# A change to a kernel

A Trainium2 kernel in Tile for eight cores. Each change is traced through the code before it is run; then its result is given, and at the end why.

## The reference

~~~python
import numpy as np
import jax
import jax.numpy as jnp
def _softmax(x, axis=-1):
    return jax.nn.softmax(x, axis=axis)
def _gelu(x):
    return jax.nn.gelu(x, approximate=True)
def _silu(x):
    return jax.nn.silu(x)
def _sigmoid(x):
    return jax.nn.sigmoid(x)
def _layernorm(x, axis=-1, eps=1e-05):
    m = jnp.mean(x, axis=axis, keepdims=True)
    v = jnp.var(x, axis=axis, keepdims=True)
    return (x - m) / jnp.sqrt(v + eps)
def _scatter_add(tgt, idx, src, axis=0):
    return tgt.at[idx].add(src)
def _segment_sum(src, seg, n):
    return jax.ops.segment_sum(src, seg, n)
kernel_name = 'mk_flamingo_gated_d1_seqx_r4_7b8cae'
def setup_float32(seed: int=0):
    np.random.seed(seed)
    _w = jnp.asarray
    def _rec_inputs():
        import jax
        import jax.numpy as jnp
        _rk = jax.random.key(0)
        x = 7.22e-05 + 1 * jax.random.normal(jax.random.fold_in(_rk, 1), (4, 512, 512), jnp.float32)
        _lenS = 512 - jax.random.randint(jax.random.fold_in(_rk, 7), (4,), 0, max(1, 512 // 4) + 1, jnp.int32)
        _lenS2 = 512 - jax.random.randint(jax.random.fold_in(_rk, 8), (4,), 0, max(1, 512 // 4) + 1, jnp.int32)
        _ctx_1024P = jax.random.normal(jax.random.fold_in(_rk, 11), (4, 16, 256), jnp.float32)
        _ctx_1024c = jax.random.dirichlet(jax.random.fold_in(_rk, 511), 0.3 * jnp.ones((16,), jnp.float32), (4, 512))
        _ctx_1024t = jnp.einsum('bsk,bkd->bsd', _ctx_1024c, _ctx_1024P)
        _ctx_1024t = _ctx_1024t * jax.lax.rsqrt(jnp.mean(jnp.square(_ctx_1024t)) + 1e-12) * 0.953939
        ctx_1024 = 2.81802e-05 + 1.00001 * (_ctx_1024t + 0.3 * jax.random.normal(jax.random.fold_in(_rk, 611), (4, 512, 256), jnp.float32))
        _g = jax.random.normal(jax.random.fold_in(_rk, 9001), (2, 1), jnp.float32)
        _g = jnp.sign(_g) * jnp.maximum(jnp.abs(_g), 1.0) + (_g == 0) * 1.0
        g_xattn = _g[0]
        g_ffn = _g[1]
        return (x, ctx_1024, g_xattn, g_ffn)
    x, ctx_1024, g_xattn, g_ffn = _rec_inputs()
    def _L0_xattn_setup():
        import jax, jax.numpy as jnp
        import numpy as np
        key = jax.random.key(0)
        ks = jax.random.split(key, 6)
        B, L, N, C, D = (8, 128, 512, 256, 128)
        return {'teacher_logits': jax.random.normal(ks[0], (B, L, N), dtype=jnp.float32), 'teacher_features': jax.random.normal(ks[1], (B, N, C), dtype=jnp.float32), 'Wq': jax.random.normal(ks[2], (D, C), dtype=jnp.float32) * (1.0 / np.sqrt(C)), 'bq': jnp.zeros((D,), dtype=jnp.float32), 'Wk': jax.random.normal(ks[3], (D, C), dtype=jnp.float32) * (1.0 / np.sqrt(C)), 'bk': jnp.zeros((D,), dtype=jnp.float32)}
    _L0_xattn_all = _L0_xattn_setup()
    _L0_xattn_in = {k: v for k, v in _L0_xattn_all.items() if k in ('Wq', 'bq', 'Wk', 'bk')}
    del _L0_xattn_all
    def _L0_ffn_setup():
        import jax, jax.numpy as jnp
        import numpy as np
        D_IN = 512
        D_OUT = 512
        EPS = 1e-05
        key = jax.random.key(0)
        k_x, k_w = jax.random.split(key)
        x = jax.random.normal(k_x, (8, 512, D_IN), dtype=jnp.float32)
        weight = jax.random.normal(k_w, (D_OUT, D_IN), dtype=jnp.float32)
        gamma = jnp.ones((D_OUT,), dtype=jnp.float32)
        beta = jnp.zeros((D_OUT,), dtype=jnp.float32)
        ln_weight = jnp.ones((D_IN,), dtype=jnp.float32)
        ln_bias = jnp.zeros((D_IN,), dtype=jnp.float32)
        return {'x': x, 'weight': weight, 'gamma': gamma, 'beta': beta, 'ln_weight': ln_weight, 'ln_bias': ln_bias}
    _L0_ffn_all = _L0_ffn_setup()
    _L0_ffn_in = {k: v for k, v in _L0_ffn_all.items() if k in ('weight', 'gamma', 'beta', 'ln_weight', 'ln_bias')}
    del _L0_ffn_all
    return {'x': x, 'ctx_1024': ctx_1024, 'g_xattn': g_xattn, 'g_ffn': g_ffn, 'L0_xattn_Wq': _L0_xattn_in['Wq'], 'L0_xattn_bq': _L0_xattn_in['bq'], 'L0_xattn_Wk': _L0_xattn_in['Wk'], 'L0_xattn_bk': _L0_xattn_in['bk'], 'L0_ffn_weight': _L0_ffn_in['weight'], 'L0_ffn_gamma': _L0_ffn_in['gamma'], 'L0_ffn_beta': _L0_ffn_in['beta'], 'L0_ffn_ln_weight': _L0_ffn_in['ln_weight'], 'L0_ffn_ln_bias': _L0_ffn_in['ln_bias']}
def reference_float32(x, ctx_1024, g_xattn, g_ffn, L0_xattn_Wq, L0_xattn_bq, L0_xattn_Wk, L0_xattn_bk, L0_ffn_weight, L0_ffn_gamma, L0_ffn_beta, L0_ffn_ln_weight, L0_ffn_ln_bias):
    import jax
    import jax.numpy as jnp
    def _L0_xattn_ref(teacher_logits, teacher_features, Wq, bq, Wk, bk):
        import jax, jax.numpy as jnp
        import numpy as np
        query = jnp.einsum('bnc,dc->bnd', teacher_features, Wq) + bq
        key = jnp.einsum('bnc,dc->bnd', teacher_features, Wk) + bk
        energy = jnp.einsum('bnd,bmd->bnm', query, key)
        attention = jax.nn.softmax(energy, axis=-1)
        x_m = jnp.einsum('bln,bmn->blm', teacher_logits, attention)
        return x_m
    def _L0_ffn_ref(x, weight, gamma, beta, ln_weight, ln_bias):
        import jax, jax.numpy as jnp
        import numpy as np
        D_IN = 512
        D_OUT = 512
        EPS = 1e-05
        mean = jnp.mean(x, axis=-1, keepdims=True)
        var = jnp.mean(jnp.square(x - mean), axis=-1, keepdims=True)
        xn = (x - mean) * jax.lax.rsqrt(var + EPS) * ln_weight + ln_bias
        quant_w = jnp.sign(weight)
        scale = jnp.max(jnp.abs(weight))
        out = jnp.einsum('bsk,ok->bso', xn, quant_w)
        return out * scale * gamma + beta
    x = x + jnp.tanh(g_xattn[0]) * _L0_xattn_ref(_layernorm(x, axis=-1), ctx_1024, L0_xattn_Wq, L0_xattn_bq, L0_xattn_Wk, L0_xattn_bk)
    x = x + jnp.tanh(g_ffn[0]) * _L0_ffn_ref(_layernorm(x, axis=-1), L0_ffn_weight, L0_ffn_gamma, L0_ffn_beta, L0_ffn_ln_weight, L0_ffn_ln_bias)
    return x
_drawn_inputs = setup_float32
def setup_float32(seed=0):
    import zlib
    import numpy as np
    out = dict(_drawn_inputs(seed))
    spreads = {'L0_xattn_bq': (0.0, 0.1),
     'L0_xattn_bk': (0.0, 0.1),
     'L0_ffn_gamma': (1.0, 0.2),
     'L0_ffn_beta': (0.0, 0.1),
     'L0_ffn_ln_weight': (1.0, 0.2),
     'L0_ffn_ln_bias': (0.0, 0.1)}
    factors = {}
    for name, (base, spread) in spreads.items():
        noise = np.random.default_rng([zlib.crc32(name.encode()), seed]).standard_normal(out[name].shape)
        drawn = base * np.exp(spread * noise) if base else spread * noise
        out[name] = jnp.asarray(drawn.astype(out[name].dtype))
    for name, factor in factors.items():
        out[name] = (out[name] * factor).astype(out[name].dtype)
    return out
def setup_inputs():
    return {k: jnp.asarray(v).astype(jnp.bfloat16) for k, v in setup_float32(0).items()}
def reference(**inputs):
    out = reference_float32(**{k: v.astype(jnp.float32) for k, v in inputs.items()})
    return jax.tree.map(lambda v: v.astype(jnp.bfloat16), out)
~~~

## The kernel

This version passes the check below.

~~~python
from contextlib import ExitStack
import concourse.bass as bass
from concourse import mybir
from concourse.kernels.custom_comms.operand import get_peer_info
from concourse.libnrt import PhysicalAddress
from concourse.replica_groups import logical_to_physical_core_id
F32 = mybir.dt.float32
BF = mybir.dt.bfloat16
ACT = mybir.ActivationFunctionType
ALU = mybir.AluOpType
AX = mybir.AxisListType
ET = mybir.EngineType
P = 128
SMALL = 132
EPS = 1e-5
def input_shard_spec():
    return {
        "x": (("core_a", "core_b"), "hbm", None),
        "ctx_1024": (("core_a", "core_b"), None, None),
        "L0_ffn_weight": (("core_b", "hbm"), None),
        "L0_ffn_gamma": (("core_b", "hbm"),),
    }
def bits(m):
    return bin(m).count("1")
def four(mask, k):
    assert mask == 0xFFFF
    return 0xF << (4 * k)
class Arm:
    def __init__(self, arm):
        self.r = arm.logical % 8
        self.h = self.r % 2
        base = arm.logical - self.r
        self.pas = [PhysicalAddress.from_phys(logical_to_physical_core_id(base + q)) for q in range(8)]
        self.pa = arm.pa
    def to(self, q):
        return get_peer_info(self.pa, self.pas[q])
    def mask(self, src, dst):
        return get_peer_info(self.pas[src], self.pas[dst]).peer_dma_mask
def kernel(tc, ins, outs):
    nc = tc.nc
    x = ins["x"][0]
    ctx = ins["ctx_1024"][0]
    out = outs[0]
    with ExitStack() as es:
        sb = es.enter_context(tc.sbuf_pool(name="sb", bufs=1))
        ps = es.enter_context(tc.psum_pool(name="ps", bufs=1))
        es.enter_context(tc.manual_schedule())
        def pst(tag, shape=None, dt=F32):
            return ps.tile(shape or [P, 512], dt, name=tag, tag=tag, bufs=4 if tag == "pp" else 1)
        def t(shape, dt, name):
            return sb.tile(shape, dt, name=name)
        ctx_sb = t([P, 4, 256], BF, "ctx_sb")
        wq_sb = t([P, 256], BF, "wq_sb")
        wk_sb = t([P, 256], BF, "wk_sb")
        x_sb = t([P, 2, 512], BF, "x_sb")
        w_sb = t([P, 512], BF, "w_sb")
        bq_sb = t([P, 1], BF, "bq_sb")
        gam = t([P, 1], BF, "gam")
        lnr = t([12, P], BF, "lnr")
        lnw = t([P, 256], BF, "lnw")
        crow = t([3, 512], BF, "crow")
        g2 = t([P, 2], BF, "g2")
        nc.scalar.preload_act_table(ACT.Exp)
        zero = t([P, 512], BF, "zero")
        nc.vector.memset(zero[:], 0.0)
        ident = t([P, P], BF, "ident")
        nc.gpsimd.memset(ident[:], 0.0)
        nc.gpsimd.dma_start(out=wk_sb[:], in_=ins["L0_xattn_Wk"][:, :])
        nc.gpsimd.dma_start(out=bq_sb[:], in_=ins["L0_xattn_bq"][:].rearrange("(p o) -> p o", o=1))
        nc.gpsimd.affine_select(
            out=ident[:], in_=ident[:], compare_op=ALU.not_equal, fill=1.0, base=0,
            pattern=[[-1, P]], channel_multiplier=1,
        )
        nc.gpsimd.dma_start(out=g2[:, 1:2], in_=ins["g_ffn"][:].partition_broadcast(P))
        nc.gpsimd.dma_start(out=gam[:], in_=ins["L0_ffn_gamma"][:].rearrange("(p o) -> p o", o=1))
        nc.gpsimd.dma_start(out=g2[:, 0:1], in_=ins["g_xattn"][:].partition_broadcast(P))
        for a in tc.SwitchCoreId([ET.SP], n=128):
            h = Arm(a).h
            hs = (h, 1 - h)
            def load_ctx(s):
                nc.sync.dma_start(
                    out=ctx_sb[:, 2 * s : 2 * s + 2],
                    in_=ctx[hs[s] * 256 : hs[s] * 256 + 256, :].rearrange("(j p) c -> p j c", p=P),
                )
            def load_x(i, s):
                nc.sync.dma_start(
                    out=x_sb[:, i, s * 256 : s * 256 + 256],
                    in_=x[i * P : (i + 1) * P, hs[s] * 256 : hs[s] * 256 + 256],
                )
            load_ctx(0)
            nc.sync.dma_start(out=wq_sb[:], in_=ins["L0_xattn_Wq"][:, :])
            load_ctx(1)
            nc.sync.dma_start(out=w_sb[:], in_=ins["L0_ffn_weight"][:, :])
            load_x(0, 0)
            load_x(0, 1)
            for k, nm in enumerate(("L0_ffn_ln_weight", "L0_ffn_ln_bias")):
                nc.sync.dma_start(out=lnr[4 * k : 4 * k + 4, :], in_=ins[nm][:].rearrange("(c p) -> c p", p=P))
            lnw_half = lambda s: ins["L0_ffn_ln_weight"][hs[s] * 256 : hs[s] * 256 + 256]
            for s in range(2):
                nc.sync.dma_start(
                    out=lnr[8 + 2 * s : 10 + 2 * s, :], in_=lnw_half(s).rearrange("(c p) -> c p", p=P)
                )
            load_x(1, 0)
            load_x(1, 1)
            nc.sync.dma_start(out=lnw[:], in_=lnw_half(1).partition_broadcast(P))
            for s in range(2):
                nc.sync.dma_start(
                    out=crow[2:3, s * 256 : s * 256 + 256],
                    in_=ins["L0_ffn_beta"][hs[s] * 256 : hs[s] * 256 + 256].rearrange("(o c) -> o c", o=1),
                )
        ones_b = t([P, P], BF, "ones_b")
        nc.vector.memset(ones_b[:], 1.0)
        mhalf = t([P, 1], F32, "mhalf")
        nc.vector.memset(mhalf[:], -0.5)
        z3 = t([1, 3], BF, "z3")
        nc.vector.memset(z3[:], 0.0)
        dm3 = t([P, 2, 3], BF, "dm3")
        nc.vector.memset(dm3[:], 0.0)
        slab = t([P, 512], BF, "slab")
        wmax = t([P, 1], BF, "wmax")
        small = t([2, SMALL], BF, "small")
        nc.vector.memset(small[:], 0.0)
        smr = t([2, 4, SMALL], BF, "smr")
        WT = t([P, 4, 512], BF, "WT")
        aown = [t([P, 4, P], BF, f"aown{i}") for i in range(2)]
        aoth = [t([P, 4, P], BF, f"aoth{i}") for i in range(2)]
        mine = [t([P, 512], BF, f"mine{i}") for i in range(2)]
        gath = [[t([P, 2, 512], BF, f"gath{i}_{q}") for q in range(4)] for i in range(2)]
        shared = [WT[:], smr[:], aoth[0][:], aoth[1][:]] + [gath[i][q][:] for i in range(2) for q in range(4)]
        cc = es.enter_context(tc.collective(replica_groups=[list(range(8))], shared_outs=shared, sems=20))
        sW, sM, sA, lS, sO = cc.sems[0], cc.sems[1], cc.sems[2:4], cc.sems[4:6], cc.sems[6:]
        def keep_warm(n, o):
            for _ in range(n):
                nc.tensor.matmul(o, lhsT=zero[:, :P], rhs=zero[:], start=True, stop=True)
        tg = t([P, 2], F32, "tg")
        xs = t([P, 2, 512], BF, "xs")
        xsT = [t([P, 4, P], BF, f"xsT{i}") for i in range(2)]
        st = t([P, 2, 2, 6], F32, "st")
        mv = t([P, 2, 2], F32, "mv")
        rs = t([P, 2], F32, "rs")
        nmean = t([P, 2], F32, "nmean")
        def power(o, var, eps):
            nc.gpsimd.tensor_scalar(out=o, in0=var, scalar1=1.0, scalar2=eps, op0=ALU.mult, op1=ALU.add)
            nc.gpsimd.tensor_tensor(out=o, in0=o, in1=mhalf[:], op=ALU.pow)
        def x_half(i, s):
            nc.vector.bn_stats(st[:, i, s], x_sb[:, i, s * 256 : s * 256 + 256])
        def x_mean(i):
            nc.vector.bn_aggr(mv[:, i], st[:, i])
        def x_rstd(i):
            power(rs[:, i : i + 1], mv[:, i, 1:2], EPS)
            nc.gpsimd.tensor_tensor(out=rs[:, i : i + 1], in0=rs[:, i : i + 1], in1=tg[:, 0:1], op=ALU.mult)
            nc.gpsimd.tensor_scalar(
                out=nmean[:, i : i + 1], in0=mv[:, i, 0:1], scalar1=-1.0, scalar2=0.0, op0=ALU.mult, op1=ALU.add
            )
        def x_scale(i):
            nc.vector.tensor_scalar(
                out=xs[:, i], in0=x_sb[:, i], scalar1=mv[:, i, 0:1], scalar2=rs[:, i : i + 1],
                op0=ALU.subtract, op1=ALU.mult,
            )
        def x_transpose(i, px):
            for c in range(4):
                nc.tensor.transpose(px[:, c, :], xs[:, i, c * P : (c + 1) * P], ident[:])
        def w_max():
            nc.vector.tensor_reduce(out=wmax[:], in_=w_sb[:], axis=AX.X, op=ALU.max, apply_absolute_value=True)
        ctxT = t([P, 2, 4, P], BF, "ctxT")
        def ctx_transposes(s):
            pc = pst("pp", [P, 2, 2, P], BF)
            for c in range(2):
                for j in range(2):
                    nc.tensor.transpose(pc[:, c, j, :], ctx_sb[:, 2 * s + j, c * P : (c + 1) * P], ident[:])
            return pc
        keep_warm(4, pst("mi")[:])
        pc = ctx_transposes(0)
        nc.vector.tensor_copy(ctxT[:, :, 0:2], pc[:])
        M = t([P, 2, 256], BF, "M")
        u = t([P, 2], F32, "u")
        pM = [pst("pp", [P, 256]), pst("pp", [P, 256])]
        for c in range(2):
            nc.tensor.matmul(pM[c][:], lhsT=wq_sb[:, c * P : (c + 1) * P], rhs=wk_sb[:], start=True, stop=True)
        nc.scalar.copy(M[:, 0], pM[0][:])
        nc.vector.tensor_copy(M[:, 1], pM[1][:])
        pc = ctx_transposes(1)
        nc.vector.tensor_copy(ctxT[:, :, 2:4], pc[:])
        pu = pst("mi", [P, 2])
        for c in range(2):
            nc.tensor.matmul(pu[:, c : c + 1], lhsT=wk_sb[:, c * P : (c + 1) * P], rhs=bq_sb[:], start=True, stop=True)
        nc.scalar.copy(u[:], pu[:])
        nc.scalar.activation(out=tg[:, 1:2], in_=g2[:, 1:2], func=ACT.Tanh)
        GT = t([P, 2, 256], BF, "GT")
        pG = [pst("pp", [P, 2, P]), pst("pp", [P, 2, P])]
        for k in range(2):
            for c in range(2):
                nc.tensor.matmul(
                    pG[k][:], lhsT=M[:, c, k * P : (k + 1) * P], rhs=ctxT[:, c, 0:2], start=c == 0, stop=c == 1
                )
        for k in range(2):
            nc.scalar.activation(
                out=GT[:, k], in_=pG[k][:].rearrange("c j p -> c (j p)"), func=ACT.Identity, bias=u[:, k : k + 1]
            )
        w_max()
        x_half(0, 0)
        x_half(0, 1)
        x_mean(0)
        p_sb = t([P, 2, 512], BF, "p_sb")
        nmax = t([P, 2], F32, "nmax")
        ssum = t([P, 2], F32, "ssum")
        rsum = t([P, 2], F32, "rsum")
        diag = t([P, 2, P], BF, "diag")
        pe = [pst("pp"), pst("pp")]
        def energies(i, c):
            nc.tensor.matmul(pe[i][:], lhsT=GT[:, c, i * P : (i + 1) * P], rhs=ctxT[:, c], start=c == 0, stop=c == 1)
        def row_max(i):
            nc.vector.tensor_reduce(out=nmax[:, i : i + 1], in_=pe[i][:], axis=AX.X, op=ALU.max, negate=True)
        def row_exp(i):
            nc.scalar.activation(
                out=p_sb[:, i, :], in_=pe[i][:], func=ACT.Exp, bias=nmax[:, i : i + 1], accum_out=ssum[:, i : i + 1]
            )
        def row_inv(i):
            nc.vector.reciprocal(rsum[:, i : i + 1], ssum[:, i : i + 1])
        def row_diag(i):
            nc.vector.tensor_scalar(
                out=diag[:, i, :], in0=ident[:], scalar1=rsum[:, i : i + 1], scalar2=None, op0=ALU.mult
            )
        def att_transpose(i, cs, pa):
            for c in cs:
                nc.tensor.matmul(
                    pa[:, c - cs[0], :], lhsT=p_sb[:, i, c * P : (c + 1) * P], rhs=diag[:, i], start=True, stop=True
                )
        sg = t([P, 512], BF, "sg")
        gs = t([P, 1], F32, "gs")
        gdiag = t([P, P], BF, "gdiag")
        nc.scalar.activation(out=sg[:], in_=w_sb[:], func=ACT.Sign)
        nc.scalar.activation(out=tg[:, 0:1], in_=g2[:, 0:1], func=ACT.Tanh)
        nc.gpsimd.tensor_tensor(out=gs[:], in0=gam[:], in1=tg[:, 1:2], op=ALU.mult)
        nc.gpsimd.tensor_scalar(
            out=gdiag[:], in0=ident[:], scalar1=gs[:, 0:1], scalar2=1.0, op0=ALU.mult, op1=ALU.mult
        )
        energies(0, 0)
        energies(1, 0)
        energies(0, 1)
        energies(1, 1)
        pf = pst("f1", [P, 4, P])
        for c in range(4):
            nc.tensor.matmul(pf[:, c, :], lhsT=sg[:, c * P : (c + 1) * P], rhs=gdiag[:], start=True, stop=True)
        pl = pst("mi", [P, 12], BF)
        nc.tensor.transpose(pl[:], lnr[:], ident[0:12, 0:12])
        pm = pst("f0", [1, P], BF)
        nc.tensor.transpose(pm[:], wmax[:], ident[:])
        nc.scalar.copy(slab[:], pf[:].rearrange("k c o -> k (c o)"))
        x_rstd(0)
        row_max(0)
        row_max(1)
        row_exp(0)
        row_exp(1)
        lncb = t([P, 2, 4], BF, "lncb")
        lnwc = t([P, 4], F32, "lnwc")
        nc.vector.tensor_copy(lncb[:].rearrange("p a c -> p (a c)"), pl[:, 0:8])
        nc.vector.tensor_reduce(out=small[0:1, P : P + 1], in_=pm[:], axis=AX.X, op=ALU.max)
        row_inv(0)
        nc.vector.tensor_copy(lnwc[:], pl[:, 8:12])
        row_diag(0)
        x_scale(0)
        pcs = pst("pt", [2, P])
        for c in range(4):
            nc.tensor.matmul(
                pcs[:], lhsT=lncb[:, :, c], rhs=slab[:, c * P : (c + 1) * P], start=c == 0, stop=c == 3
            )
        nc.scalar.copy(small[:, 0:P], pcs[:])
        def die_sends(m, pieces_for):
            tr = []
            for k in range(4):
                q = m.r // 4 * 4 + k
                i = m.to(q)
                j = m.r % 4
                pieces = pieces_for(
                    (j + 2 * (q % 2)) % 4, q % 2,
                    lambda ap, sem, i=i: bass.Dst(ap, rid=i.peer_routing_id, pnc=i.peer_pid, write_sem=sem.sem),
                )
                tr.append(bass.RemoteDMATransfer(dma_engine_mask=four(i.peer_dma_mask, (k + j) % 4), pieces=pieces))
            return tr
        def slab_pieces(j, odd, dst):
            if not odd:
                return [([slab[:]], [dst(WT[:, j], sW)])]
            return [
                ([slab[:, 0:256]], [dst(WT[:, j, 256:512], sW)]),
                ([slab[:, 256:512]], [dst(WT[:, j, 0:256], sW)]),
            ]
        def small_pieces(j, odd, dst):
            return [([small[:]], [dst(smr[:, j], sM)])]
        for a in tc.SwitchCoreId([ET.Pool], n=128):
            cc.remote_dma_fused(die_sends(Arm(a), slab_pieces), local_sem=lS[0])
        for a in tc.SwitchCoreId([ET.Pool], n=128):
            cc.remote_dma_fused(die_sends(Arm(a), small_pieces), local_sem=lS[0])
        row_inv(1)
        nc.vector.tensor_copy(z3[:, 2:3], tg[0:1, 1:2])
        row_diag(1)
        pa = pst("f1", [P, 4, P])
        att_transpose(0, range(4), pa)
        nc.scalar.copy(aown[0][:], pa[:])
        px = pst("f0", [P, 4, P], BF)
        x_transpose(0, px)
        nc.vector.tensor_copy(xsT[0][:], px[:])
        x1c = [t([P, 512], BF, f"x1c{i}") for i in range(2)]
        x1T = [t([P, 4, P], BF, f"x1T{i}") for i in range(2)]
        x1b = [t([P, 512], F32, f"x1b{i}") for i in range(2)]
        st2 = t([P, 2, 2, 6], F32, "st2")
        mv2 = t([P, 2, 2], F32, "mv2")
        r2 = t([P, 2], F32, "r2")
        dmr = t([3, 2, P], BF, "dmr")
        z3r = t([3, P], BF, "z3r")
        pp = [[None, None], [None, None]]
        pff = [None, None]
        def nch(c, k):
            return k if c < 2 else (k + 2) % 4
        def wchunk(c):
            return WT[:, :, c * P : (c + 1) * P]
        def flat(ap):
            return ap.rearrange("l c m -> l (c m)")
        def x1_start(i, s):
            pp[i][s] = pst("pp", [P, 2, P])
            nc.tensor.matmul(
                flat(pp[i][s][:]), lhsT=ident[:], rhs=x_sb[:, i, s * 256 : s * 256 + 256], start=True, stop=False
            )
        def x1_chunk(i, c):
            for k in range(4):
                nc.tensor.matmul(
                    pp[i][c // 2][:, c % 2], lhsT=xsT[i][:, k], rhs=att[c][:, nch(c, k)], start=False,
                    stop=c % 2 == 1 and k == 3,
                )
        def x1_centre(i, s):
            o, p = x1c[i][:, s * 256 : s * 256 + 256], flat(pp[i][s][:])
            if s == 0 or i == 1:
                nc.scalar.activation(out=o, in_=p, func=ACT.Identity, bias=nmean[:, i : i + 1])
            else:
                nc.vector.scalar_tensor_tensor(
                    out=o, in0=p, scalar=mv[:, i, 0:1], in1=lnw[:], op0=ALU.subtract, op1=ALU.mult
                )
        def x1_stats(i, s):
            nc.vector.bn_stats(st2[:, i, s], flat(pp[i][s][:]))
        def x1_transpose(i, s, tag):
            pt = pst(tag, [P, 2, P], BF)
            for c in range(2):
                m = s * 256 + c * P
                nc.tensor.transpose(pt[:, c], x1c[i][:, m : m + P], ident[:])
            if s == 0 or i == 1:
                for c in range(2):
                    k = 2 * s + c
                    nc.scalar.mul(x1T[i][:, k], pt[:, c], lnwc[:, k : k + 1])
            else:
                nc.scalar.copy(x1T[i][:, 2:4], pt[:])
        pa = [pst("pt", [P, 2, P]), pst("mi", [P, 2, P])]
        for g in range(2):
            att_transpose(1, range(2 * g, 2 * g + 2), pa[g])
        nc.scalar.copy(aown[1][:, 0:2], pa[0][:])
        nc.vector.tensor_copy(aown[1][:, 2:4], pa[1][:])
        for a in tc.SwitchCoreId([ET.Pool], n=128):
            m = Arm(a)
            i = m.to(m.r ^ 1)
            for s in range(2):
                cc.remote_dma(
                    aoth[s][:], aown[s][:], remote_sem=sA[s], pid=i.peer_pid, routing_id=i.peer_routing_id,
                    dma_engine_mask=i.peer_dma_mask, local_sem=lS[0],
                )
        att = aown + aoth
        def ffn_chunk(i, c):
            nc.tensor.matmul(pff[i][:], lhsT=x1T[i][:, c], rhs=wchunk(c), start=c == 0, stop=False)
        def stats(i):
            nc.vector.bn_aggr(mv2[:, i], st2[:, i])
            nc.vector.tensor_tensor(out=dm3[:, i, 0:1], in0=mv[:, i, 0:1], in1=mv2[:, i, 0:1], op=ALU.subtract)
            power(r2[:, i : i + 1], mv2[:, i, 1:2], EPS * EPS / (1 + EPS))
        def r2_scale(i):
            nc.gpsimd.tensor_tensor(out=r2[:, i : i + 1], in0=r2[:, i : i + 1], in1=sc[:], op=ALU.mult)
        def mean_row(i, tag):
            pd = pst(tag, [3, P])
            nc.tensor.matmul(pd[:], lhsT=dm3[:, i], rhs=ident[:], start=True, stop=True)
            nc.scalar.copy(dmr[:, i], pd[:])
        def residual(i, s):
            cols = slice(s * 256, s * 256 + 256)
            nc.vector.tensor_tensor(out=x1b[i][:, cols], in0=flat(pp[i][s][:]), in1=bias[:, cols], op=ALU.add)
        def finish(i):
            pf2 = pff[i][:].rearrange("l j o -> l (j o)")
            nc.tensor.matmul(pf2, lhsT=dmr[:, i], rhs=crow[:], start=False, stop=True)
            nc.vector.scalar_tensor_tensor(
                out=mine[i][:], in0=pf2, scalar=r2[:, i : i + 1], in1=x1b[i][:], op0=ALU.mult, op1=ALU.add
            )
        def out_slot(i, q):
            return sO[7 * i + q - 1]
        def send_stage(i):
            for a in tc.SwitchCoreId([ET.Pool, ET.SP] + [ET.Activation] * i, n=128):
                m = Arm(a)
                if m.r:
                    n = m.to(0)
                    dst = lambda ap: bass.Dst(
                        ap, rid=n.peer_routing_id, pnc=n.peer_pid, write_sem=out_slot(i, m.r).sem
                    )
                    g = gath[i][m.r // 2][:, m.r % 2]
                    if m.h == 0:
                        pieces = [([mine[i][:]], [dst(g)])]
                    else:
                        pieces = [
                            ([mine[i][:, 0:256]], [dst(g[:, 256:512])]),
                            ([mine[i][:, 256:512]], [dst(g[:, 0:256])]),
                        ]
                    cc.remote_dma_fused(
                        [bass.RemoteDMATransfer(dma_engine_mask=n.peer_dma_mask, pieces=pieces)], local_sem=lS[1]
                    )
                    if i:
                        cc.wait_inc(
                            lS[1], 2 * bits(n.peer_dma_mask), acquire_for_writing=[mine[0][:], mine[1][:]],
                            block_collective=True,
                        )
                else:
                    ov = out.rearrange("b (h i p) m -> i p (b h) m", h=2, i=2)
                    nc.sync.dma_start(out=ov[i, :, 0], in_=mine[i][:])
                    for n, q in enumerate((1, 2, 4, 5, 6, 3, 7)):
                        g = gath[i][q // 2][:, q % 2]
                        cc.wait_inc(out_slot(i, q), bits(m.mask(q, 0)), acquire=[g])
                        queue = nc.scalar if i and n % 2 == 0 else nc.sync
                        queue.dma_start(out=ov[i, :, q], in_=g)
        cc.wait_inc(sW, 16, acquire=[WT[:]])
        cc.wait_inc(sA[0], 16, acquire=[aoth[0][:]])
        cc.wait_inc(sA[1], 16, acquire=[aoth[1][:]])
        cc.wait_inc(sM, 16, acquire=[smr[:]])
        x_half(1, 0)
        x_half(1, 1)
        nc.vector.tensor_reduce(out=z3[:, 1:2], in_=smr[0:1, :, P], axis=AX.X, op=ALU.max)
        nc.vector.tensor_copy(crow[0:2, :].rearrange("r (j o) -> r j o", j=4), smr[:, :, 0:P])
        x_mean(1)
        x_rstd(1)
        x1_start(0, 0)
        x1_chunk(0, 0)
        pff[0] = pst("f0", [P, 4, P])
        x1_start(0, 1)
        x1_start(1, 0)
        x1_start(1, 1)
        x1_chunk(0, 1)
        x1_centre(0, 0)
        x1_stats(0, 0)
        x1_chunk(0, 2)
        pz = pst("mi", [P, P + 1])
        nc.tensor.matmul(pz[0:3, 0:P], lhsT=z3[:], rhs=ones_b[0:1, :], start=True, stop=True)
        nc.tensor.matmul(pz[:, P : P + 1], lhsT=ones_b[0:1, :], rhs=z3[:, 1:2], start=True, stop=True)
        sc = t([P, 1], F32, "sc")
        nc.scalar.copy(z3r[:], pz[0:3, 0:P])
        nc.scalar.mul(sc[:], pz[:, P : P + 1], (1 + EPS) ** -0.5)
        x1_chunk(0, 3)
        x1_transpose(0, 0, "pt")
        bias = t([P, 512], F32, "bias")
        pb = pst("mi")
        nc.tensor.matmul(pb[:], lhsT=z3r[:], rhs=crow[:], start=True, stop=True)
        x1_centre(0, 1)
        x_scale(1)
        x1_transpose(0, 1, "f1")
        x1_stats(0, 1)
        ffn_chunk(0, 0)
        nc.scalar.copy(bias[:], pb[:])
        px = pst("pt", [P, 4, P], BF)
        x_transpose(1, px)
        stats(0)
        r2_scale(0)
        nc.vector.tensor_copy(xsT[1][:], px[:])
        residual(0, 0)
        residual(0, 1)
        ffn_chunk(0, 1)
        ffn_chunk(0, 2)
        mean_row(0, "mi")
        x1_chunk(1, 0)
        x1_chunk(1, 1)
        x1_centre(1, 0)
        x1_stats(1, 0)
        ffn_chunk(0, 3)
        finish(0)
        send_stage(0)
        x1_chunk(1, 2)
        x1_transpose(1, 0, "pt")
        x1_chunk(1, 3)
        x1_centre(1, 1)
        x1_stats(1, 1)
        x1_transpose(1, 1, "mi")
        stats(1)
        r2_scale(1)
        pff[1] = pst("f1", [P, 4, P])
        ffn_chunk(1, 0)
        ffn_chunk(1, 1)
        residual(1, 0)
        residual(1, 1)
        mean_row(1, "pt")
        ffn_chunk(1, 2)
        ffn_chunk(1, 3)
        finish(1)
        cc.wait_inc(
            lS[0], 64, acquire_for_writing=[slab[:], small[:], aown[0][:], aown[1][:]], block_collective=True
        )
        send_stage(1)
~~~

## The check

Each version is built for the chip and then run in the instruction-level simulator with its race detector on. The run must end, and the outputs must be finite and agree with the reference within bounds. A version can fail by a data race, a semaphore race, a deadlock, NaN or inf, wrong values, a read of memory that it has not written, or a refusal by the build. The simulator fills memory that was never written with NaN and refuses most reads of bytes that still belong to an earlier tile. Tile gives a tile its slot at its first write; tiles of one tag take their slots in the order in which the code first writes them, while other ready work may be reordered; a deadlock over slots is found when the kernel is built.

## Change 1, to the kernel above

~~~diff
--- before.py
+++ after.py
@@ -342,12 +342,10 @@
             for c in range(2):
                 m = s * 256 + c * P
                 nc.tensor.transpose(pt[:, c], x1c[i][:, m : m + P], ident[:])
-            if s == 0 or i == 1:
-                for c in range(2):
-                    k = 2 * s + c
-                    nc.scalar.mul(x1T[i][:, k], pt[:, c], lnwc[:, k : k + 1])
-            else:
-                nc.scalar.copy(x1T[i][:, 2:4], pt[:])
+            return pt
+        def x1T_copy(i, k, pt):
+            w = lnwcs if i else lnwc
+            nc.scalar.mul(x1T[i][:, k], pt[:, k % 2], w[:, k : k + 1])
         pa = [pst("pt", [P, 2, P]), pst("mi", [P, 2, P])]
         for g in range(2):
             att_transpose(1, range(2 * g, 2 * g + 2), pa[g])
@@ -362,11 +360,18 @@
                     dma_engine_mask=i.peer_dma_mask, local_sem=lS[0],
                 )
         att = aown + aoth
-        def ffn_chunk(i, c):
-            nc.tensor.matmul(pff[i][:], lhsT=x1T[i][:, c], rhs=wchunk(c), start=c == 0, stop=False)
+        def ffn_chunk(i, c, g=None):
+            o, w = (pff[0], wchunk(c)) if g is None else (pff[1][g], wchunk(c)[:, 2 * g : 2 * g + 2])
+            nc.tensor.matmul(o[:], lhsT=x1T[i][:, c], rhs=w, start=c == 0, stop=False)
         def stats(i):
             nc.vector.bn_aggr(mv2[:, i], st2[:, i])
-            nc.vector.tensor_tensor(out=dm3[:, i, 0:1], in0=mv[:, i, 0:1], in1=mv2[:, i, 0:1], op=ALU.subtract)
+            if i:
+                nc.vector.tensor_scalar(
+                    out=dm3[:, 1, 0:1], in0=mv[:, 1, 0:1], scalar1=mv2[:, 1, 0:1], scalar2=sc[:, 0:1],
+                    op0=ALU.subtract, op1=ALU.mult,
+                )
+            else:
+                nc.vector.tensor_tensor(out=dm3[:, 0, 0:1], in0=mv[:, 0, 0:1], in1=mv2[:, 0, 0:1], op=ALU.subtract)
             power(r2[:, i : i + 1], mv2[:, i, 1:2], EPS * EPS / (1 + EPS))
         def r2_scale(i):
             nc.gpsimd.tensor_tensor(out=r2[:, i : i + 1], in0=r2[:, i : i + 1], in1=sc[:], op=ALU.mult)
@@ -377,46 +382,58 @@
         def residual(i, s):
             cols = slice(s * 256, s * 256 + 256)
             nc.vector.tensor_tensor(out=x1b[i][:, cols], in0=flat(pp[i][s][:]), in1=bias[:, cols], op=ALU.add)
-        def finish(i):
-            pf2 = pff[i][:].rearrange("l j o -> l (j o)")
-            nc.tensor.matmul(pf2, lhsT=dmr[:, i], rhs=crow[:], start=False, stop=True)
+        def finish(i, g=None):
+            o = (pff[0] if g is None else pff[1][g])[:].rearrange("l j o -> l (j o)")
+            cols = slice(0, 512) if g is None else slice(g * 256, g * 256 + 256)
+            nc.tensor.matmul(o, lhsT=dmr[:, i], rhs=crow[:, cols], start=False, stop=True)
             nc.vector.scalar_tensor_tensor(
-                out=mine[i][:], in0=pf2, scalar=r2[:, i : i + 1], in1=x1b[i][:], op0=ALU.mult, op1=ALU.add
-            )
+                out=mine[i][:, cols], in0=o, scalar=r2[:, i : i + 1], in1=x1b[i][:, cols], op0=ALU.mult, op1=ALU.add
+            )
+        ov = out.rearrange("b (h i p) m -> i p (b h) m", h=2, i=2)
+        arrivals = (1, 2, 4, 5, 6, 3, 7)
         def out_slot(i, q):
             return sO[7 * i + q - 1]
-        def send_stage(i):
-            for a in tc.SwitchCoreId([ET.Pool, ET.SP] + [ET.Activation] * i, n=128):
+        def send(m, i, parts):
+            n = m.to(0)
+            g = gath[i][m.r // 2][:, m.r % 2]
+            pieces = []
+            for src in parts:
+                at = [slice(256 * (s ^ m.h), 256 * (s ^ m.h) + 256) for s in src]
+                a, b = mine[i][:, 256 * src[0] : 256 * src[-1] + 256], g[:, at[0].start : at[-1].stop]
+                pieces.append(
+                    ([a], [bass.Dst(b, rid=n.peer_routing_id, pnc=n.peer_pid, write_sem=out_slot(i, m.r).sem)])
+                )
+            cc.remote_dma_fused(
+                [bass.RemoteDMATransfer(dma_engine_mask=n.peer_dma_mask, pieces=pieces)], local_sem=lS[1]
+            )
+        def arrived(m, i, q, n):
+            a = gath[i][q // 2][:, q % 2]
+            cc.wait_inc(out_slot(i, q), n * bits(m.mask(q, 0)), acquire=[a])
+            return a
+        def send_first():
+            for a in tc.SwitchCoreId([ET.Pool, ET.SP], n=128):
                 m = Arm(a)
                 if m.r:
-                    n = m.to(0)
-                    dst = lambda ap: bass.Dst(
-                        ap, rid=n.peer_routing_id, pnc=n.peer_pid, write_sem=out_slot(i, m.r).sem
+                    send(m, 0, [(0,), (1,)] if m.h else [(0, 1)])
+                else:
+                    nc.sync.dma_start(out=ov[0, :, 0], in_=mine[0][:])
+                    for q in arrivals:
+                        nc.sync.dma_start(out=ov[0, :, q], in_=arrived(m, 0, q, 1))
+        def send_second():
+            for a in tc.SwitchCoreId([ET.Pool, ET.SP, ET.Activation], n=128):
+                m = Arm(a)
+                if m.r:
+                    for g in range(2):
+                        send(m, 1, [(g,)])
+                    cc.wait_inc(
+                        lS[1], 3 * bits(m.mask(m.r, 0)), acquire_for_writing=[mine[0][:], mine[1][:]],
+                        block_collective=True,
                     )
-                    g = gath[i][m.r // 2][:, m.r % 2]
-                    if m.h == 0:
-                        pieces = [([mine[i][:]], [dst(g)])]
-                    else:
-                        pieces = [
-                            ([mine[i][:, 0:256]], [dst(g[:, 256:512])]),
-                            ([mine[i][:, 256:512]], [dst(g[:, 0:256])]),
-                        ]
-                    cc.remote_dma_fused(
-                        [bass.RemoteDMATransfer(dma_engine_mask=n.peer_dma_mask, pieces=pieces)], local_sem=lS[1]
-                    )
-                    if i:
-                        cc.wait_inc(
-                            lS[1], 2 * bits(n.peer_dma_mask), acquire_for_writing=[mine[0][:], mine[1][:]],
-                            block_collective=True,
-                        )
                 else:
-                    ov = out.rearrange("b (h i p) m -> i p (b h) m", h=2, i=2)
-                    nc.sync.dma_start(out=ov[i, :, 0], in_=mine[i][:])
-                    for n, q in enumerate((1, 2, 4, 5, 6, 3, 7)):
-                        g = gath[i][q // 2][:, q % 2]
-                        cc.wait_inc(out_slot(i, q), bits(m.mask(q, 0)), acquire=[g])
-                        queue = nc.scalar if i and n % 2 == 0 else nc.sync
-                        queue.dma_start(out=ov[i, :, q], in_=g)
+                    nc.sync.dma_start(out=ov[1, :, 0], in_=mine[1][:])
+                    for n, q in enumerate(arrivals):
+                        queue = nc.sync if n % 2 else nc.scalar
+                        queue.dma_start(out=ov[1, :, q], in_=arrived(m, 1, q, 2))
         cc.wait_inc(sW, 16, acquire=[WT[:]])
         cc.wait_inc(sA[0], 16, acquire=[aoth[0][:]])
         cc.wait_inc(sA[1], 16, acquire=[aoth[1][:]])
@@ -443,20 +460,27 @@
         sc = t([P, 1], F32, "sc")
         nc.scalar.copy(z3r[:], pz[0:3, 0:P])
         nc.scalar.mul(sc[:], pz[:, P : P + 1], (1 + EPS) ** -0.5)
+        lnwcs = t([P, 4], F32, "lnwcs")
         x1_chunk(0, 3)
-        x1_transpose(0, 0, "pt")
+        pt = x1_transpose(0, 0, "pt")
+        x1T_copy(0, 0, pt)
+        x1T_copy(0, 1, pt)
         bias = t([P, 512], F32, "bias")
         pb = pst("mi")
         nc.tensor.matmul(pb[:], lhsT=z3r[:], rhs=crow[:], start=True, stop=True)
         x1_centre(0, 1)
         x_scale(1)
-        x1_transpose(0, 1, "f1")
+        pt = x1_transpose(0, 1, "f1")
+        nc.scalar.copy(x1T[0][:, 2:4], pt[:])
         x1_stats(0, 1)
         ffn_chunk(0, 0)
         nc.scalar.copy(bias[:], pb[:])
         px = pst("pt", [P, 4, P], BF)
         x_transpose(1, px)
         stats(0)
+        nc.gpsimd.tensor_scalar(
+            out=lnwcs[:], in0=lnwc[:], scalar1=sc[:, 0:1], scalar2=1.0, op0=ALU.mult, op1=ALU.mult
+        )
         r2_scale(0)
         nc.vector.tensor_copy(xsT[1][:], px[:])
         residual(0, 0)
@@ -467,28 +491,34 @@
         x1_chunk(1, 0)
         x1_chunk(1, 1)
         x1_centre(1, 0)
-        x1_stats(1, 0)
         ffn_chunk(0, 3)
         finish(0)
-        send_stage(0)
+        send_first()
+        x1_stats(1, 0)
         x1_chunk(1, 2)
-        x1_transpose(1, 0, "pt")
+        pt = x1_transpose(1, 0, "pt")
         x1_chunk(1, 3)
+        x1T_copy(1, 0, pt)
         x1_centre(1, 1)
+        x1T_copy(1, 1, pt)
         x1_stats(1, 1)
-        x1_transpose(1, 1, "mi")
+        pff[1] = [pst("f1", [P, 2, P]), pst("f0", [P, 2, P])]
+        for g in range(2):
+            ffn_chunk(1, 0, g)
+        pt = x1_transpose(1, 1, "mi")
+        x1T_copy(1, 2, pt)
+        x1T_copy(1, 3, pt)
         stats(1)
-        r2_scale(1)
-        pff[1] = pst("f1", [P, 4, P])
-        ffn_chunk(1, 0)
-        ffn_chunk(1, 1)
         residual(1, 0)
         residual(1, 1)
+        for g in range(2):
+            ffn_chunk(1, 1, g)
         mean_row(1, "pt")
-        ffn_chunk(1, 2)
-        ffn_chunk(1, 3)
-        finish(1)
+        for g in range(2):
+            ffn_chunk(1, 2, g)
+            ffn_chunk(1, 3, g)
+            finish(1, g)
         cc.wait_inc(
             lS[0], 64, acquire_for_writing=[slab[:], small[:], aown[0][:], aown[1][:]], block_collective=True
         )
-        send_stage(1)
+        send_second()
~~~

### Trace

1. The hunks, in order.
 - `x1_transpose` returns `pt`. The scaled copies move to `x1T_copy(i, k, pt)`, which uses `lnwcs` for i=1 and `lnwc` for i=0.
 - `ffn_chunk` gains `g`, which selects the [P,2,P] tile `pff[1][g]` and half of `wchunk(c)`. `stats(1)` multiplies the mean difference by `sc`.
 - `finish` gains `g` and 256-column slices of `crow`, `x1b`, `mine`. `send_stage` splits into `send_first` and `send_second`; touched are `gath`, `sO`, `lS[1]`, with waits `2 * bits` on `sO` and `3 * bits` on `lS[1]`.
 - New tile `lnwcs`, written on GpSimd. The layer-0 call sites are spelled out.
 - Row block 1 is reordered, `r2_scale(1)` is gone, and `pff[1]` takes tags f1 and f0.

2. Algebra of block 1. Before, the output was `r2*sc*(x1c*lnw @ W + dm*crow0) + x1b`. Now `x1T[1]` holds x1c·lnw·sc and `dm3[:, 1, 0:1]` holds (mean − mean2)·sc. `finish` multiplies by `r2[:, 1:2]`, which `power` leaves without `sc`. Is any term unscaled or scaled twice? The last matmul has `lhsT=dmr[:, i]`, from `dm3[:, 1]`, whose columns 1 and 2 stay zero from `nc.vector.memset(dm3[:], 0.0)`. It therefore contributes only dm·sc·crow[0]. Max and beta enter through `bias` in `x1b`, unchanged. Each product carries `sc` once. The values are bf16 as before, so relative rounding is alike.

3. Block 0. `r2_scale(0)` remains, and `stats(0)` takes the unscaled branch. `x1T_copy(0, 0/1)` uses `lnwc`. Columns 2:4 come from `nc.scalar.copy(x1T[0][:, 2:4], pt[:])`, with `lnw` already applied by `x1_centre(0, 1)`. This is the old split exactly.

4. Is `x1c[1]` free of `lnw` in both halves, as the scaling by `lnwcs` needs? `if s == 0 or i == 1` in `x1_centre` gives Identity with `nmean` only. The indices are k=0,1 with the s=0 tile and k=2,3 with the s=1 tile; `pt[:, k % 2]` gives 0,1,0,1. Closed.

5. Are the new sources written first? `sc` is written by `nc.scalar.mul(sc[:], ...)` well before `stats(0)`. `lnwc` is written before the exchanges. `lnwcs` is written in full [P,4] by the GpSimd `tensor_scalar`, ahead in code of `x1T_copy(1, 0, pt)`. All its operands are in SBUF, so the Trainium skill's PSUM rule, that GpSimd cannot touch PSUM, is kept. In `stats(1)` the two pointer scalars are `mv2[:, 1, 0:1]` and `sc[:, 0:1]`, both F32, so the shared-dtype requirement of the Vector engine page holds. `mv2` as pointer scalar comes from the preceding Vector `bn_aggr`. That page warns of stale same-engine reads without a semaphore; Tile tracks the read-after-write and emits that wait.

6. Weight halves. `wchunk(c)` is `WT[:, :, c*P:(c+1)*P]`, shape [128,4,128] with dims k, j, o. `[:, 2*g : 2*g+2]` gives j=0,1 for g=0 and j=2,3 for g=1, so output columns 0:256 and 256:512. The output is `pff[1][g]` of [P,2,P], 256 fp32 = 1 KiB, within one bank. `finish(1, g)` flattens it to 256 and uses `crow[:, cols]` with cols g*256. `x1b` and `mine` use the same columns. Shapes agree.

7. Accumulation groups. `start=c == 0` opens each g in its own tile, f1 and f0, hence separate banks. Could one start clear the other's written bits? A start clears its own bank only. Both groups stay open through c=1,2,3, and the `finish` matmul has `stop=True`. PE writing f0 while Vector reads f1 in `finish(1, 0)` meets different banks.

8. PSUM slots, taking each tag's last sequence.
 - f0: `pff[0]`, last read by the Vector op of `finish(0)`; then `pff[1][1]`, first written in `ffn_chunk(1, 0, 1)`, later in code.
 - f1: the `x1_transpose(0, 1, "f1")` tile, read by the scalar copy; then `pff[1][0]`.
 - pt: `px`, copied to `xsT[1]`; then the transpose (1,0), read by `x1T_copy(1,0)` and `(1,1)`; then `pd` of `mean_row(1, "pt")`. All readers of the transpose precede `mean_row(1, "pt")`.
 - mi: `pb`, copied to `bias`; then `pd` of block 0; then the transpose (1,1).
 - pp: four tiles as before.
 Could the delayed copy `x1T_copy(1, 1)` after `x1_centre(1, 1)` make a cycle? Scalar order is copy(1,0), centre(1,1), copy(1,1). Centre needs `x1_chunk(1, 3)` on PE, which sits before the f1 and f0 matmuls and waits on nothing later. No cycle.

9. Order of reads in block 1. `x1_stats(1, 0)` moved past `send_first()`; it still follows `x1_chunk(1, 1)` and precedes `stats(1)`. `ffn_chunk(1, 0, g)` follows both copies (1,0) and (1,1). Chunks 2 and 3 follow `x1T_copy(1, 2)` and `(1, 3)`. `dmr[:, 1]` comes from `mean_row(1, "pt")` before `finish(1, 0)`. `r2[:, 1:2]` comes from `power` in `stats(1)`. Nothing precedes its writer.

10. First send. For h=0, parts `[(0, 1)]`: at = 0:256, 256:512, a = `mine[0][:, 0:512]`, b = `g[:, 0:512]`. For h=1, parts `[(0,), (1,)]`: 0:256 goes to 256:512 and 256:512 goes to 0:256. Both match the old pieces. The receiver waits `1 * bits`, as before: two pieces of one transfer count once per engine, which agrees with `sW` reaching 16 from four sources of four engines even for odd receivers with two pieces.

11. Second send. For g=0, h=0: `mine[1][:, 0:256]` to `g[:, 0:256]`; h=1: to 256:512. For g=1 the complement. The two destinations are disjoint and cover the slot. Each call is its own transfer, so `sO[7+q-1]` gets 2·bits. Could the wait pass with one half missing? `arrived(m, 1, q, 2)` waits 2·bits, the full sum; each call gives at most bits, so neither can stand in for the other. The Trainium skill's DMA warning on shared semaphores concerns intermediate counts, and here the total is awaited.

12. `lS[1]` on a sender: one call in `send_first` and two in `send_second`, so 3·bits. The wait is `3 * bits(m.mask(m.r, 0))`, placed after the `for g` loop. `mask(m.r, 0)` is the pair used by `to(0)`, since the receiver's `mask(q, 0)` already had to equal the sender's mask. `lS[0]`: slab 16, small 16, two `aown` sends of 16 each, total 64, unchanged.

13. Semaphore indices: i=0 gives sO[0..6], i=1 gives 7..13; 20−6 = 14 exist. Disjoint.

14. Core 0 queues. `arrived` is evaluated as an argument, so its `wait_inc` precedes the `dma_start`. Even n uses scalar and odd n sync, as before. Engine lists `[Pool, SP]` and `[Pool, SP, Activation]` match the old expression for i=0 and i=1. Core 0 issues no send and the peers do not wait on it here, so no cross-core cycle arises.

15. Scope of names. `send` has its own `g`, and the outer `g` only feeds `(g,)`. `finish` reads `pff[1]` as a list only when `g` is given, and `finish(0)` has `g=None`. `lnwcs` adds 16 bytes per partition before padding, negligible.

16. Weighing. No fault was found. The riskiest new access is core 0's read of a `gath[1]` slot filled by two separate transfers. It closes on `cc.wait_inc(out_slot(i, q), n * bits(m.mask(q, 0)), acquire=[a])` with n=2. Next is reuse of f0 under `pff[1][1]`, closed by the Vector read of `finish(0)` coming earlier. The forecast is a pass, with some residual doubt about how the builder treats two fused sends on one remote semaphore.

Verdict before the run: it passes the check (chance of passing: 88 in 100).

### Result

The version passed the check.

## Why change 1 passed

A near version gave wrong values:

~~~text
AssertionError: relative error 1.001379e+00 > 2e-2
assert 1.001379310800024 < 0.02
~~~

From that version to this one (the hunks that bear on the fault; 6 others are left out):

~~~diff
--- before.py
+++ after.py
@@ -378,44 +383,56 @@
             cols = slice(s * 256, s * 256 + 256)
             nc.vector.tensor_tensor(out=x1b[i][:, cols], in0=flat(pp[i][s][:]), in1=bias[:, cols], op=ALU.add)
-        def finish(i):
-            pf2 = pff[i][:].rearrange("l j o -> l (j o)")
-            nc.tensor.matmul(pf2, lhsT=dmr[:, i], rhs=crow[:], start=False, stop=True)
+        def finish(i, g=None):
+            o = (pff[0] if g is None else pff[1][g])[:].rearrange("l j o -> l (j o)")
+            cols = slice(0, 512) if g is None else slice(g * 256, g * 256 + 256)
+            nc.tensor.matmul(o, lhsT=dmr[:, i], rhs=crow[:, cols], start=False, stop=True)
             nc.vector.scalar_tensor_tensor(
-                out=mine[i][:], in0=pf2, scalar=r2[:, i : i + 1], in1=x1b[i][:], op0=ALU.mult, op1=ALU.add
-            )
+                out=mine[i][:, cols], in0=o, scalar=r2[:, i : i + 1], in1=x1b[i][:, cols], op0=ALU.mult, op1=ALU.add
+            )
+        ov = out.rearrange("b (h i p) m -> i p (b h) m", h=2, i=2)
+        arrivals = (1, 2, 4, 5, 6, 3, 7)
         def out_slot(i, q):
             return sO[7 * i + q - 1]
-        def send_stage(i):
-            for a in tc.SwitchCoreId([ET.Pool, ET.SP] + [ET.Activation] * i, n=128):
+        def send(m, i, parts):
+            n = m.to(0)
+            g = gath[i][m.r // 2][:, m.r % 2]
+            pieces = []
+            for src in parts:
+                at = [slice(256 * (s ^ m.h), 256 * (s ^ m.h) + 256) for s in src]
+                a, b = mine[i][:, 256 * src[0] : 256 * src[-1] + 256], g[:, at[0].start : at[-1].stop]
+                pieces.append(
+                    ([a], [bass.Dst(b, rid=n.peer_routing_id, pnc=n.peer_pid, write_sem=out_slot(i, m.r).sem)])
+                )
+            cc.remote_dma_fused(
+                [bass.RemoteDMATransfer(dma_engine_mask=n.peer_dma_mask, pieces=pieces)], local_sem=lS[1]
+            )
+        def arrived(m, i, q, n):
+            a = gath[i][q // 2][:, q % 2]
+            cc.wait_inc(out_slot(i, q), n * bits(m.mask(q, 0)), acquire=[a])
+            return a
+        def send_first():
+            for a in tc.SwitchCoreId([ET.Pool, ET.SP], n=128):
                 m = Arm(a)
                 if m.r:
-                    n = m.to(0)
-                    dst = lambda ap: bass.Dst(
-                        ap, rid=n.peer_routing_id, pnc=n.peer_pid, write_sem=out_slot(i, m.r).sem
+                    send(m, 0, [(0,), (1,)] if m.h else [(0, 1)])
+                else:
+                    nc.sync.dma_start(out=ov[0, :, 0], in_=mine[0][:])
+                    for q in arrivals:
+                        nc.sync.dma_start(out=ov[0, :, q], in_=arrived(m, 0, q, 1))
+        def send_second():
+            for a in tc.SwitchCoreId([ET.Pool, ET.SP, ET.Activation], n=128):
+                m = Arm(a)
+                if m.r:
+                    for g in range(2):
+                        send(m, 1, [(g,)])
+                    cc.wait_inc(
+                        lS[1], 3 * bits(m.mask(m.r, 0)), acquire_for_writing=[mine[0][:], mine[1][:]],
+                        block_collective=True,
                     )
-                    g = gath[i][m.r // 2][:, m.r % 2]
-                    if True:
-                        pieces = [([mine[i][:]], [dst(g)])]
-                    else:
-                        pieces = [
-                            ([mine[i][:, 0:256]], [dst(g[:, 256:512])]),
-                            ([mine[i][:, 256:512]], [dst(g[:, 0:256])]),
-                        ]
-                    cc.remote_dma_fused(
-                        [bass.RemoteDMATransfer(dma_engine_mask=n.peer_dma_mask, pieces=pieces)], local_sem=lS[1]
-                    )
-                    if i:
-                        cc.wait_inc(
-                            lS[1], 2 * bits(n.peer_dma_mask), acquire_for_writing=[mine[0][:], mine[1][:]],
-                            block_collective=True,
-                        )
                 else:
-                    ov = out.rearrange("b (h i p) m -> i p (b h) m", h=2, i=2)
-                    nc.sync.dma_start(out=ov[i, :, 0], in_=mine[i][:])
-                    for n, q in enumerate((1, 2, 4, 5, 6, 3, 7)):
-                        g = gath[i][q // 2][:, q % 2]
-                        cc.wait_inc(out_slot(i, q), bits(m.mask(q, 0)), acquire=[g])
-                        queue = nc.scalar if i and n % 2 == 0 else nc.sync
-                        queue.dma_start(out=ov[i, :, q], in_=g)
+                    nc.sync.dma_start(out=ov[1, :, 0], in_=mine[1][:])
+                    for n, q in enumerate(arrivals):
+                        queue = nc.sync if n % 2 else nc.scalar
+                        queue.dma_start(out=ov[1, :, q], in_=arrived(m, 1, q, 2))
         cc.wait_inc(sW, 16, acquire=[WT[:]])
         cc.wait_inc(sA[0], 16, acquire=[aoth[0][:]])
~~~

The riskiest place is the column order of the two sends into `gath`. A core with h = 1 loads its x columns by `hs = (h, 1 - h)`, so its local columns 0:256 are output columns 256:512. Core 0 copies each gathered slot to `ov` unchanged, so the sender has to undo the swap.

The new `send` does this with `256 * (s ^ m.h)`. For h = 1, piece 0 goes to 256:512 and piece 1 to 0:256; for h = 0 nothing moves. `send_first` gives odd cores `[(0,), (1,)]`, and `send_second` sends each half by itself. Each half in `mine[1]` is one `finish(1, g)`, and the `2 * bits` in `arrived` makes core 0's later read of the slot wait for both sends; the call itself holds no engine.

The near version has `if True:` where the kernel before change 1, which also passes, has `if m.h == 0:`. Every odd core then sends `mine[i][:]` straight into `g`, so four of the eight slots arrive with halves exchanged. All values stay finite and all counts are met, so nothing fires but the comparison, at relative error 1.001379 against 0.02. The message names no lines; the tie is by the differing code.

The algebra also holds. `lnwcs` and the scaled `dm3[:, 1, 0:1]` each carry `sc` once, which replaces `r2_scale(1)`. These rules come from the code.

The trace in hindsight. The forecast was right. Steps 10 and 11 decided it, with the half mapping worked for both parities; step 2 closed the scaling. Recounted: 14 output semaphores from 20 − 6, 64 on `lS[0]` from four sixteens, and three sends on `lS[1]`. The result settles for the simulator the doubt left in step 16: two fused sends on one output semaphore are accepted and their sum is awaited. Behaviour on the chip was not run.

To carry over. When a send is split or rewritten and cores hold their columns in an order that depends on parity, work out source and destination slices for both parities, and check that the receiver's wait counts every separate transfer.
